# A change to a kernel

A Trainium2 kernel in raw Bass. Each change is traced through the code before it is run; then its result is given, and at the end why.

## The inputs

From the reference program:

~~~python
kernel_name = 'mk_flamingo_gated_d2_seqx_r4_d2bd43'
~~~

The reference program's inputs, by name, type and shape:

~~~text
x: float32 [128, 128, 256]
ctx_1024: float32 [128, 128, 256]
mask_BxSxS2_ik1: int32 [128, 128, 128]
g_xattn: float32 [2]
g_ffn: float32 [2]
L0_ffn_kernel: bfloat16 [256, 256]
L0_ffn_input_scale: float32 [1]
L0_ffn_kernel_scale: float32 [1]
L0_ffn_bias: bfloat16 [256]
L1_xattn_Wq: float32 [256, 256]
L1_xattn_bq: float32 [256]
L1_xattn_Wk: float32 [256, 256]
L1_xattn_bk: float32 [256]
L1_xattn_Wv: float32 [256, 256]
L1_xattn_bv: float32 [256]
L1_xattn_Wo: float32 [256, 256]
L1_xattn_bo: float32 [256]
L1_ffn_weight: float32 [256, 256]
L1_ffn_gamma: float32 [256]
L1_ffn_beta: float32 [256]
~~~

## The kernel

This version passes the check below. Parts that the changes do not touch are left out, as marked.

~~~python
from contextlib import ExitStack
import concourse.bass as bass
from concourse import mybir
FP32 = mybir.dt.float32
BF16 = mybir.dt.bfloat16
I32 = mybir.dt.int32
U32 = mybir.dt.uint32
ALU = mybir.AluOpType
ACT = mybir.ActivationFunctionType
AX = mybir.AxisListType
P = 128
D = 256
H = 16
DH = D // H
G = 4
HG = H // G
DC = D // P
VW = DH + 1
RING = 4
UNROLL = 2 * RING
EPS = 1e-5
SCALE = float(DH) ** -0.5
MASKED = -float(2 ** 100)
ROUND = 1.5 * 2.0 ** 23
F8_ROUND = 1.5 * 2.0 ** 20
F8_LEAST = 2.0 ** -6
F8_MOST = 448.0
F8_UP = 9.0 / 8.0 * 2.0 ** 119
# ... lines 29 to 32 left out
def build(nc, x, ctx, mask, g_xattn, g_ffn, f8_kernel, in_scale, kernel_scale, f8_bias,
          wq, bq, wk, bk, wv, bv, wo, bo, w_tern, gamma, beta, out):
    NB = x.shape[0]
# ... lines 36 to 42 left out
    with stack:
        def sb(name, shape, dt):
            return stack.enter_context(nc.sbuf_tensor(name, shape, dt))
# ... lines 46 to 49 left out
        X = sb("X", [P, NB * D], FP32)
        identf = sb("identf", [P, P], FP32)
        ident = sb("ident", [P, P], BF16)
        gate = sb("gate", [P, 4], FP32)
        scales = sb("scales", [P, 4], FP32)
        inv_sk = sb("inv_sk", [P, 1], FP32)
        f8_bias_bc = sb("f8_bias_bc", [P, D], BF16)
# ... lines 57 to 67 left out
        shift4 = sb("shift4", [P, NB], FP32)
        rstd4 = sb("rstd4", [P, NB], FP32)
        absmax = sb("absmax", [P, NB], FP32)
        U = [sb(f"U{n}", [P, 4, P], FP32)[:, :, :] for n in range(RING)]
        UM = [sb(f"UM{n}", [P, 4, 2, P], FP32)[:, :, :, :] for n in range(RING)]
        a_probs = [sb(f"probs{n}", [P, H // 2, P], FP32)[:, :, :] for n in range(2)]
        spare = sb("spare", [P, 4 * D], FP32)
        a_e = spare[:, 2 * D:4 * D]
        xn_T = sb("xn_T", [P, DC, 2, P], FP32)[:, :, :, :]
        xn_flat = xn_T.rearrange("p c b t -> p (c b t)")
        A_T_LAST = (NB - 14) // 2
# ... lines 79 to 84 left out
        V = [sb(f"V{n}", [P, H, VW], FP32) for n in range(RING)]
# ... lines 86 to 90 left out
        attn_T = sb("attn_T", [P, G, P], FP32)
# ... lines 92 to 94 left out
        nmax = sb("nmax", [P, H], FP32)
        rden = sb("rden", [P, H], FP32)
        attn = sb("attn", [P, D], FP32)
        ff_xy = sb("ff_xy", [P, 2, D], BF16)
        a_y = [sb(f"ff_y{n}", [P, 2, D], BF16)[:, :, :] for n in range(2)]
# ... lines 100 to 105 stand in the diff
        mask_b = [sb(f"mask_b{n}", [P, P], BF16)[:, :] for n in range(RING)]
        heads_eo = sb("heads_eo", [P, 2], FP32)
        a_stat = sb("a_stat", [P, 2, 4, 2], FP32)
        a_rstd = sb("a_rstd", [P, 2, 4], FP32)
        a_shift = sb("a_shift", [P, 2, 4], FP32)
        a_var = sb("a_var", [P, 4], FP32)
        zero_col = sb("zero_col", [P, 1], FP32)
        a_nmax = sb("a_nmax", [P, 2, H], FP32)
# ... lines 114 to 119 left out
        c_x = [a_probs[n // 2][:, n % 2 * HG:(n % 2 + 1) * HG, :].rearrange("p h t -> p (h t)") for n in range(RING)]
# ... lines 121 to 124 left out
        max_pair = ps("bank_max", [P, 2, HG, P], FP32)
        exp_pair = ps("bank_exp", [P, 2, HG, P], FP32)
        bank_max = [max_pair[:, n, :, :] for n in range(2)]
        bank_exp = [exp_pair[:, n, :, :] for n in range(2)]
        bank_t = [ps(f"bank_t{n}", [P, 512], FP32) for n in range(2)]
        bank_o = ps("bank_o", [P, 512], FP32)
        bank_m = ps("bank_m", [P, 512], FP32)
        bank_tb = [b[:, :].bitcast(BF16) for b in bank_t]
        bank_y = [b.rearrange("p h t -> p (h t)") for b in bank_max + bank_exp]
        bank_x = [b[:, :] for b in (*bank_t, bank_o, bank_m)]
# ... lines 135 to 137 left out
        bv_cols = attn_T[:, 0:DC, :]
# ... lines 139 to 169 left out
        a_v_made = sem("a_v_made")
# ... lines 171 to 174 left out
        a_probs_made = sem("a_probs_made")
        a_attn_made = sem("a_attn_made")
        a_attn_out = sem("a_attn_out")
        a_attn_back = sem("a_attn_back")
        a_attn_normed = sem("a_attn_normed")
        a_x_added = sem("a_x_added")
        a_fx_made = sem("a_fx_made")
        a_ff_scaled = sem("a_ff_scaled")
        a_grid_made = sem("a_grid_made")
        a_grid_added = sem("a_grid_added")
        a_fq_made = sem("a_fq_made")
        a_fq_Td = sem("a_fq_Td")
        a_fq_out = sem("a_fq_out")
        a_fy_made = sem("a_fy_made")
        a_y_out = sem("a_y_out")
        a_y_used = sem("a_y_used")
# ... lines 191 to 225 left out
        c_normed_v = sem("c_normed_v")
        c_normed_p = sem("c_normed_p")
        c_Td = sem("c_Td")
        c_out = sem("c_out")
        c_q_made = sem("c_q_made")
# ... lines 231 to 237 stand in the diff
        B_LO, B_HI = -7, NB + 8
        def step_of(run, i):
            run(i, i % UNROLL, lambda off: 0 <= i + off < NB)
        def both_passes(run_a, run_b, settle=lambda: None):
            for i in range(A_LO, A_ALONE):
                step_of(run_a, i)
                if i < 13:
                    settle()
            for i in range(A_ALONE, A_HI):
                step_of(run_a, i)
                settle()
                step_of(run_b, i - AB)
                settle()
            for i in range(B_ALONE, B_HI):
                step_of(run_b, i)
                if i < 9 or i >= NB - 8:
                    settle()
        def steps_c(run, lo, hi):
            for i in range(lo, hi):
                run(i, i % RING, lambda off: 0 <= i + off < NB // 2)
        def xs(b):
            return X[:, b * D:(b + 1) * D]
        def xs2(b):
            return X[:, b * D:(b + 2) * D]
# ... lines 262 to 266 left out
        def ctx_landed(b, again):
            return ctx_in[b % RING], 16 * (again * NB // RING + b // RING + 1)
        def sh_T_landed(b, again):
            return sh_T_in[b % 2], 16 * (again * NB // 2 + b // 2 + 1)
# ... lines 271 to 274 left out
        def upto(n):
            return min(max(n, 0), NB)
# ... lines 277 to 283 left out
        def _(sp):
            for tile, src in ((gate[:, 0:2], rows(g_xattn)), (gate[:, 2:4], rows(g_ffn)),
                              (scales[:, 0:1], rows(in_scale)), (scales[:, 1:2], rows(kernel_scale)),
                              (f8_bias_bc[:, :], rows(f8_bias)),
# ... lines 288 to 295 left out
                sp.dma_start(tile, src).then_inc(consts_in, 16)
            for n, w in enumerate((wq, wk, wv, wo, w_tern)):
                sp.dma_start(X[:, (NB - 10 + 2 * n) * D:(NB - 8 + 2 * n) * D].rearrange("p (c n) -> p c n", c=DC),
                             w.rearrange("(c p) n -> p c n", p=P)).then_inc(weights_in, 16)
            def step_a(i, k, live):
                if i == 13:
                    sp.wait_ge(tern_made, 1)
                if live(3):
                    if live(-1):
                        sp.wait_ge(a_v_made, i)
                    sp.dma_start(a_ctx[(k + 3) % RING], ctx_d[:, i + 3, :]).then_inc(ctx_in[(k + 3) % RING], 16)
                if live(7):
                    sp.dma_start(xs(i + 7), x_d[:, i + 7, :]).then_inc(x_in[(k + 7) % UNROLL], 16)
                if live(0):
# ... lines 310 to 315 stand in the diff
            def step_b(i, k, live):
                if live(4):
                    if i < 0:
                        sp.wait_ge(a_v_made, NB + i + 1)
                        sp.wait_ge(*ctx_T_landed(NB + i))
                    else:
                        sp.wait_ge(b_v_proj, i + 1)
                    sp.dma_start(a_ctx[k % RING], out_d[:, i + 4, :]).then_inc(ctx_in[k % RING], 16)
                if live(3):
                    if live(1):
                        sp.wait_ge(b_mask_made, i + 2)
                    sp.dma_start(mask_i[(k + 1) % 2], mask_d[:, i + 3, :]).then_inc(mask_in[(k + 1) % 2], 16)
                if live(0):
                    sp.wait_ge(b_mask_made, i + 1)
                    if live(-2):
                        sp.wait_ge(b_exp_seeded, 2 * i - 2)
                    sp.dma_start(mask_T[k % 2], mask_b[k % RING], transpose=True).then_inc(mask_T_in[k % 2], 16)
                    sp.wait_ge(b_shift_made, i + 1)
                    if live(-2):
# ... lines 335 to 344 stand in the diff
                sp.wait_ge(c_x_done, i + 1)
                sp.dma_start(out_d[:, 2 * i:2 * i + 2, :], x_view[:, 2 * i:2 * i + 2, :]).then_inc(stored[i % RING], 16)
            for n in range(RING):
                sp.wait_ge(stored[n], 16 * (NB // 2 // RING))
        @block.gpsimd
        def _(pool):
            own = [0]
            def mine(ins):
                own[0] += 1
                ins.then_inc(pool_own, 1)
            def settle():
                pool.wait_ge(pool_own, own[0])
            mine(nc.gpsimd.memset(ident[:, :], 0.0))
            mine(nc.gpsimd.memset(identf[:, :], 0.0))
            settle()
            for m in (ident, identf):
# ... lines 361 to 376 left out
            def step_a(i, k, live):
                odd = k % 2 == 1
                if odd and (live(3) or live(-5)):
# ... lines 380 to 382 left out
                    mine(nc.gpsimd.tensor_tensor(a_var[:, lo:hi], a_stat[:, s, lo:hi, 1],
                                                 eps_col[:, 0:1].broadcast_to([P, hi - lo]), ALU.add))
                    nc.gpsimd.tensor_tensor(a_shift[:, s, lo:hi], zero_col[:, 0:1].broadcast_to([P, hi - lo]),
                                            a_stat[:, s, lo:hi, 0], ALU.subtract).then_inc(a_stats_got, 1)
                    settle()
                    mine(nc.gpsimd.tensor_tensor(a_rstd[:, s, lo:hi], a_var[:, lo:hi],
                                                 eps_col[:, 1:2].broadcast_to([P, hi - lo]), ALU.pow))
                    settle()
                    nc.gpsimd.tensor_tensor(a_shift[:, s, lo:hi], a_shift[:, s, lo:hi], a_rstd[:, s, lo:hi], ALU.mult)\
                      .then_inc(a_norm, 1)
                if live(1):
                    s = (k + 1) % RING
                    pool.wait_ge(a_in_out, i + 2)
                    mine(nc.gpsimd.tensor_scalar(UM[s][:, :, 0, :], U[s][:, :, :], heads_eo[:, 0:1], 0.0,
# ... lines 397 to 406 stand in the diff
                    if live(-1):
# ... lines 408 to 413 stand in the diff
                    nc.gpsimd.tensor_tensor(grid_of, grid_of, a_e, ALU.add).then_inc(a_grid_added, 1)
            def step_b(i, k, live):
                odd = k % 2 == 1
                s = k // 2 % 2
                if odd and (live(5) or live(-7)):
                    lo, hi = 0 if live(-7) else 2, 4 if live(5) else 2
                    pool.wait_ge(b_stats, b_stats_by(i - 1))
                    mine(nc.gpsimd.tensor_tensor(a_var[:, lo:hi], a_stat[:, s, lo:hi, 1],
                                                 eps_col[:, 0:1].broadcast_to([P, hi - lo]), ALU.add))
                    nc.gpsimd.tensor_tensor(a_shift[:, s, lo:hi], zero_col[:, 0:1].broadcast_to([P, hi - lo]),
                                            a_stat[:, s, lo:hi, 0], ALU.subtract).then_inc(b_stats_got, 1)
                    settle()
                    mine(nc.gpsimd.tensor_tensor(a_rstd[:, s, lo:hi], a_var[:, lo:hi],
                                                 eps_col[:, 1:2].broadcast_to([P, hi - lo]), ALU.pow))
                    settle()
                    if live(-7):
                        mine(nc.gpsimd.tensor_tensor(rstd4[:, i - 7:i - 5], a_rstd[:, s, 0:2],
                                                     zero_col[:, 0:1].broadcast_to([P, 2]), ALU.add))
                        nc.gpsimd.tensor_tensor(shift4[:, i - 7:i - 5], a_shift[:, s, 0:2], a_rstd[:, s, 0:2],
                                                ALU.mult).then_inc(b_n2_ready, 1)
                    if live(5):
                        nc.gpsimd.tensor_tensor(a_shift[:, s, 2:4], a_shift[:, s, 2:4], a_rstd[:, s, 2:4], ALU.mult)\
                          .then_inc(b_n1_made, 1)
                if live(1):
                    if odd:
                        pool.wait_ge(b_qk_made, i + 3)
                    mine(nc.gpsimd.tensor_scalar(k_eo[(k + 1) % 2][:, :, 0, :], kT[(k + 1) % UNROLL], heads_eo[:, 0:1],
                                                 0.0, ALU.mult, ALU.add))
                    nc.gpsimd.tensor_scalar(k_eo[(k + 1) % 2][:, :, 1, :], kT[(k + 1) % UNROLL], heads_eo[:, 1:2], 0.0,
                                            ALU.mult, ALU.add).then_inc(b_masked, 1)
                if live(0):
                    for e in range(2):
                        mine(nc.gpsimd.tensor_scalar(q_eo[k % RING][:, :, e, :], qT[k % RING], heads_eo[:, e:e + 1], 0.0,
                                                     ALU.mult, ALU.add))
                    mine(nc.gpsimd.tensor_tensor(xs(i), xs(i), bo_bc[:, :], ALU.add))
                if live(-7):
                    pool.wait_ge(b_n2_made, i - 6)
                    mine(nc.gpsimd.tensor_tensor(n2[k % 2], n2[k % 2], gamma_bc[:, :], ALU.mult))
                    settle()
                    nc.gpsimd.tensor_tensor(n2[k % 2], n2[k % 2], beta_bc[:, :], ALU.add).then_inc(b_n2_scaled, 1)
                if live(0):
                    if live(-1):
                        pool.wait_ge(*sh_T_landed(i - 1, 1))
                    else:
                        pool.wait_ge(*sh_T_landed(NB - 1, 0))
                    pool.wait_ge(b_max_made, i + 1)
                    top_of_shift(k % 2).then_inc(b_shift_made, 1)
            both_passes(step_a, step_b, settle)
            pool.drain().then_inc(pass_end, 1)
            pool.wait_ge(pass_end, 5)
            def step_c(i, k, live):
                if live(3):
                    if live(-1):
                        pool.wait_ge(c_Td, i)
                    for n in range(2):
                        b = 2 * i + 6 + n
                        nc.gpsimd.tensor_scalar(c_x[(k + 3) % RING][:, n * D:(n + 1) * D], xs(b), col(rstd4, b),
                                                col(shift4, b), ALU.mult, ALU.add).then_inc(c_normed_p, 1)
            steps_c(step_c, 0, NB // 2)
        @block.scalar
        def _(act):
            act.wait_ge(consts_in, 16 * CONSTS)
            nc.scalar.activation(gate[:, :], gate[:, :], ACT.Tanh).then_inc(gates_made, 1)
            for n in range(4):
                act.wait_ge(set_w_T, n + 1)
                nc.scalar.activation(wT[n][:, :, :].rearrange("p c n -> p (c n)"), bank_t[n % 2][:, :], ACT.Copy)\
                  .then_inc(set_w_out, 1)
            act.wait_ge(set_w_T, 5)
            nc.scalar.activation(tern[:, :, :].rearrange("p c n -> p (c n)"), bank_t[0][:, :], ACT.Copy)\
              .then_inc(tern_made, 1)
            def attn_copy():
                return nc.scalar.activation(attn_T[:, :, :].rearrange("p g t -> p (g t)"), bank_o[:, :], ACT.Copy)
            def exp_of(n):
                return nc.scalar.activation(a_probs[n], exp_pair[:, :, :, :].rearrange("p i h t -> p (i h) t"), ACT.Exp,
                                            scale=SCALE)
            def normed(dst, b, s, n):
                return nc.scalar.activation(dst, xs(b), ACT.Identity, bias=a_shift[:, s, n:n + 1],
                                            scale=a_rstd[:, s, n:n + 1])
            def step_a(i, k, live):
                odd = k % 2 == 1
                if odd and live(2):
                    normed(a_xn[1], i + 2, (k // 2 + 1) % 2, 3).then_inc(a_xn_made, 1)
                if not odd and live(-5):
                    normed(ff_xy[:, 1, :], i - 5, (k + 7) // 2 % 2, 1).then_inc(a_fx_made, 1)
                if live(-2):
                    act.wait_ge(a_scores, 2 * (i - 2) + 1)
                    exp_of(1).then_inc(a_probs_made, 1)
                if live(1):
                    if live(-3):
                        act.wait_ge(*ctx_T_landed(i - 3))
# ... lines 504 to 515 stand in the diff
                        act.wait_ge(a_fq_made, p)
                    elif p >= 2:
                        act.wait_ge(a_fq_made, p - 1)
                    act.wait_ge(a_fx_made, p + 1)
                    nc.scalar.activation(a_t(p), ff_xy[:, :, :].rearrange("p b n -> p (b n)"), ACT.Copy,
                                         scale=scales[:, 2:3]).then_inc(a_ff_scaled, 1)
# ... lines 522 to 527 stand in the diff
                    if live(-7):
                        act.wait_ge(a_ff_scaled, (i - 7) // 2 + 1)
# ... lines 530 to 542 stand in the diff
                                            ACT.Copy)
            def step_b(i, k, live):
                odd = k % 2 == 1
                if live(5) and not live(4):
                    act.wait_ge(b_primed, 1)
# ... lines 548 to 553 left out
                if not odd and live(4):
# ... lines 555 to 557 left out
                if live(-7):
                    if odd:
# ... lines 560 to 562 left out
                    nc.scalar.activation(n2[k % 2], xs(i - 7), ACT.Identity, bias=col(shift4, i - 7),
                                         scale=col(rstd4, i - 7)).then_inc(b_n2_made, 1)
# ... lines 565 to 567 left out
                if live(-3):
                    act.wait_ge(b_cn_Td, i - 2)
                    nc.scalar.activation(cn_nT.rearrange("p c t -> p (c t)"), bank_t[1][:, D:2 * D], ACT.Copy)\
                      .then_inc(b_cn_out, 1)
                if live(1):
                    act.wait_ge(b_v_proj, i + 2)
                    nc.scalar.activation(V[(k + 1) % RING][:, :, 0:DH],
                                         bank_m[:, 0:D].rearrange("p (h d) -> p h d", d=DH), ACT.Copy)\
# ... lines 576 to 581 left out
                if live(4):
                    act.wait_ge(b_in_Td, i + 5)
                    nc.scalar.activation(xn_T[:, :, k % 2, :], bank_t[0][:, 0:D].rearrange("p (c t) -> p c t", c=DC),
                                         ACT.Copy).then_inc(b_in_out, 1)
                if live(-2):
                    act.wait_ge(b_attn_made, i - 1)
                    attn_copy().then_inc(b_attn_out, 1)
            both_passes(step_a, step_b)
            act.drain().then_inc(pass_end, 1)
            act.wait_ge(pass_end, 5)
            def step_c(i, k, live):
                if live(0):
                    act.wait_ge(c_Td, i + 1)
                    for c in range(DC):
                        last = nc.scalar.activation(c_f[k][:, c, :, :],
                                                    bank_x[k].rearrange("p (b c t) -> p c b t", b=2, c=DC)[:, c],
                                                    ACT.Identity, bias=gb_T[:, 1, c:c + 1], scale=gb_T[:, 0, c:c + 1])
                    last.then_inc(c_out, 1)
                if i < 0:
                    nc.scalar.activation(c_x[(k + 3) % RING][:, 0:D], xs(2 * i + 6), ACT.Identity,
                                         bias=col(shift4, 2 * i + 6), scale=col(rstd4, 2 * i + 6))\
                      .then_inc(c_normed, 1)
            steps_c(step_c, -3, NB // 2)
        @block.vector
        def _(vec):
            own = [0]
            def mine(ins):
                own[0] += 1
                ins.then_inc(vec_own, 1)
                return own[0]
# ... lines 612 to 618 stand in the diff
                return a_stats_done[0]
            def edge():
                settle()
                vec.wait_ge(a_stats, a_stats_done[0])
                if b_stats_done[0]:
                    vec.wait_ge(b_stats, b_stats_done[0])
            def b_stat_of(ins):
                b_stats_done[0] += 1
                ins.then_inc(b_stats, 1)
                return b_stats_done[0]
            mine(v.memset(ones, 1.0))
            mine(v.memset(a_stat[:, :, :, :], 1.0))
            mine(v.memset(bank_o[:, :], 0.0))
            vec.wait_ge(consts_in, 16 * CONSTS)
            v.tensor_copy(bv_cols, bv_T[:, :].rearrange("p (c o) -> p c o", o=1).broadcast_to([P, DC, P]))\
             .then_inc(bv_made, 1)
            mine(v.reciprocal(scales[:, 2:3], scales[:, 0:1]))
            mine(v.reciprocal(inv_sk[:, :], scales[:, 1:2]))
            mine(v.tensor_tensor(scales[:, 3:4], scales[:, 0:1], scales[:, 1:2], ALU.mult))
            settle()
            mine(v.tensor_scalar(scales[:, 3:4], scales[:, 3:4], 1.0 / (F8_UP * F8_DOWN), None, ALU.mult))
            vec.wait_ge(ident_made, 2)
            eo = identf[:, :].rearrange("p (a e d) -> p a e d", e=2, d=DH)
            for e in range(2):
                mine(v.tensor_reduce(heads_eo[:, e:e + 1], eo[:, :, e, :], axis=AX.XY, op=ALU.max))
            def round_f8(dst, t, e):
                mine(v.tensor_scalar(e.bitcast(U32), t.bitcast(U32), EXPONENT, None, ALU.bitwise_and))
                settle()
                mine(v.tensor_scalar(e, e, F8_LEAST, F8_ROUND, ALU.max, ALU.mult))
                settle()
                mine(v.tensor_tensor(t, t, e, ALU.add))
                settle()
                return v.tensor_tensor(dst, t, e, ALU.subtract)
            for c in range(DC):
                mine(v.tensor_scalar(ff_t[:, :], f8_w[:, c, :], inv_sk[:, :], None, ALU.mult))
                settle()
                mine(round_f8(attn[:, :], ff_t[:, :], ff_e[:, :]))
                settle()
                mine(v.scalar_tensor_tensor(ff_e[:, :], attn[:, :], -1.0, attn[:, :], ALU.mult, ALU.max))
# ... lines 658 to 660 left out
                mine(v.reciprocal(ff_t[:, :], ff_e[:, :]))
                mine(v.tensor_scalar(attn[:, :], attn[:, :], F8_DOWN, None, ALU.mult))
                settle()
                mine(v.scalar_tensor_tensor(f8_w[:, c, :], ff_t[:, :], 0.0, attn[:, :], ALU.mult, ALU.add))
                settle()
            vec.wait_ge(weights_in, 16 * 5)
            wt = X[:, (NB - 2) * D:NB * D]
            absw = scratch2[:, 2 * D:4 * D]
            mine(v.scalar_tensor_tensor(absw, wt, -1.0, wt, ALU.mult, ALU.max))
# ... lines 670 to 672 left out
            mine(v.tensor_scalar(nmax[:, 1:2], bank_m[:, 0:1], 1.0 / (D * D), THRESHOLD, ALU.mult, ALU.mult))
            settle()
            mine(v.tensor_scalar(nmax[:, 2:3], nmax[:, 1:2], -1.0, None, ALU.mult))
# ... lines 676 to 679 left out
            mine(v.tensor_tensor(kept, absw, kept, ALU.mult))
# ... lines 681 to 687 left out
            mine(v.tensor_scalar(nmax[:, 5:6], bank_m[:, 1:2], 1.0, None, ALU.max))
            settle()
            mine(v.reciprocal(nmax[:, 6:7], nmax[:, 5:6]))
            settle()
            mine(v.tensor_tensor(alpha[:, :], bank_m[:, 2:3], nmax[:, 6:7], ALU.mult))
            vec.wait_ge(gates_made, 1)
            vec.wait_ge(bv_out, 1)
            mine(v.tensor_tensor(bo_bc[:, :], max_pair[:, 0, 0:2, :].rearrange("p h t -> p (h t)"), bo_bc[:, :], ALU.add))
            settle()
            mine(v.tensor_scalar(bo_bc[:, :], bo_bc[:, :], gate[:, 1:2], None, ALU.mult))
# ... lines 698 to 705 stand in the diff
                return v.tensor_reduce(a_nmax[:, k2, n * H // 2:(n + 1) * H // 2],
                                       max_pair[:, :, :, :].rearrange("p i h t -> p (i h) t"), axis=AX.X,
                                       op=ALU.max, negate=True)
# ... lines 709 to 760 stand in the diff
            def max_seed(ring):
                return v.tensor_copy(max_pair[:, :, :, :].rearrange("p i h t -> p (i h) t"),
                                     mask_b[ring].rearrange("p (o t) -> p o t", o=1).broadcast_to([P, H // 2, P]))
            def step_b(i, k, live):
                odd = k % 2 == 1
# ... lines 766 to 768 left out
                if live(-4):
                    vec.wait_ge(b_y_made, i - 3)
                    v.scalar_tensor_tensor(xs(i - 4), bank_m[:, D:2 * D], gate[:, 1:2], xs(i - 4),
                                           ALU.mult, ALU.add).then_inc(b_y_added, 1)
                if live(-5):
                    vec.wait_ge(b_y_added, i - 4)
                    n_f = b_stat_of(v.bn_stats(st6_b[n][:, 6:12], xs(i - 5)))
                if live(7):
                    n_bn = b_stat_of(v.bn_stats(st6_b[n][:, 0:6], xs(i + 7)))
# ... lines 778 to 782 left out
                if live(-3):
                    vec.wait_ge(b_attn_back, i - 2)
                    mine(v.reciprocal(rden[:, :], bank_oh[:, :, DH]))
                    settle()
                    attn_scaled().then_inc(b_attn_normed, 1)
                if live(1):
                    vec.wait_ge(*mask_landed(i + 1))
                    v.tensor_scalar(mask_b[(k + 1) % RING], mask_i[(k + 1) % 2], 0.0, MASKED,
                                    ALU.is_equal, ALU.mult).then_inc(b_mask_made, 1)
                def biased(pair, part):
                    return v.tensor_tensor(pair.rearrange("p c b t -> p c (b t)"),
                                           bank_t[0][:, :].rearrange("p (c n) -> p c n", c=DC),
                                           bqk_T[:, part * DC:(part + 1) * DC].rearrange("p (c o) -> p c o", o=1)
                                           .broadcast_to([P, DC, 2 * P]), ALU.add)
                if odd and live(1) or not odd and live(2):
                    vec.wait_ge(b_qk_proj, i + 3)
                    (biased(k_pair[(k + 1) // 2 % RING], 1) if odd else biased(q_pair[(k + 2) // 2 % 2], 0))\
                        .then_inc(b_qk_made, 1)
                if odd and (live(7) or live(-5)) and (live(3) or live(-9)) and not live(0):
# ... lines 802 to 821 left out
            vec.wait_ge(b_n2_used, NB)
            mine(v.tensor_reduce(nmax[:, 0:1], absmax[:, :], axis=AX.X, op=ALU.max))
            settle()
            v.tensor_copy(spread, nmax[:, 0:1].broadcast_to([P, P])).then_inc(scale_in, 1)
            vec.wait_ge(scale_all, 1)
            mine(v.tensor_reduce(nmax[:, 1:2], bank_t[0][:, 0:P], axis=AX.X, op=ALU.max))
            settle()
            mine(v.tensor_scalar(nmax[:, 2:3], nmax[:, 1:2], 1e-8, 1.0 / QMAX, ALU.max, ALU.mult))
            settle()
            mine(v.reciprocal(nmax[:, 3:4], nmax[:, 2:3]))
            mine(v.tensor_tensor(nmax[:, 4:5], nmax[:, 2:3], alpha[:, :], ALU.mult))
            settle()
            mine(v.tensor_scalar(rstd4[:, :], rstd4[:, :], nmax[:, 3:4], None, ALU.mult))
            mine(v.tensor_scalar(shift4[:, :], shift4[:, :], nmax[:, 3:4], None, ALU.mult))
            mine(v.tensor_scalar(gb_T[:, 1, :], gb_T[:, 1, :], nmax[:, 3:4], None, ALU.mult))
# ... lines 837 to 839 left out
            def step_c(i, k, live):
                if live(0):
                    vec.wait_ge(c_out, i + 1)
                    v.tensor_scalar(c_qT[k].rearrange("p c b t -> p (c b t)"), c_f[k].rearrange("p c b t -> p (c b t)"),
                                    ROUND, ROUND, ALU.add, ALU.subtract).then_inc(c_q_made, 1)
                if live(-1):
                    vec.wait_ge(c_y_made, i)
                    v.scalar_tensor_tensor(xs2(2 * i - 2), bank_y[(k + 3) % RING],
                                           nmax[:, 4:5], xs2(2 * i - 2), ALU.mult, ALU.add).then_inc(c_x_done, 1)
                if i < 0:
                    v.tensor_scalar(c_x[(k + 3) % RING][:, D:2 * D], xs(2 * i + 7), col(rstd4, 2 * i + 7),
                                    col(shift4, 2 * i + 7), ALU.mult, ALU.add).then_inc(c_normed_v, 1)
            steps_c(step_c, -3, NB // 2 + 1)
        @block.tensor
        def _(pe):
# ... lines 855 to 857 left out
            def weight_T(n):
                w = X[:, (NB - 10 + 2 * n) * D:(NB - 8 + 2 * n) * D]
                for ic in range(DC):
                    for oc in range(DC):
                        last = nc.tensor.transpose(
                            bank_t[n % 2][:, (ic * DC + oc) * P:(ic * DC + oc + 1) * P],
                            w[:, oc * D + ic * P:oc * D + (ic + 1) * P], identf[:, :])
# ... lines 865 to 870 left out
            mm(bank_m[:, 0:1], ones, nmax[:, 0:1], start=True, stop=True).then_inc(tern_tot, 1)
            pe.wait_ge(tern_sum, 2)
            mm(bank_m[:, 1:3], ones, nmax[:, 3:5], start=True, stop=True).then_inc(tern_tot, 1)
            pe.wait_ge(set_w_out, 4)
            weight_T(4)
            pe.wait_ge(bv_made, 1)
            for c in range(DC):
                last = mm(max_pair[:, 0, 0:2, :].rearrange("p h t -> p (h t)"), bv_cols[:, c, :], woT[:, c, :],
# ... lines 879 to 889 stand in the diff
                    if r == 3 and masked:
                        pe.wait_ge(a_masked, masked)
                    last = mm(exp_pair[:, r % 2, :, :], ones_b[32 * r:32 * r + 32, :],
                              sh_T[ring][32 * r:32 * r + 32, :], start=start, stop=False, skip_group_check=True)
# ... lines 894 to 900 left out
            def weigh(k4, n, c, j):
                r, e = 2 * n + j // 2, j % 2
                return mm(bank_o[32 * j:32 * j + VW, (2 * c + n) * P:(2 * c + n + 1) * P],
                          V[k4][:, 8 * c + 2 * r + e, :], a_probs[n][:, r % 2 * HG + 2 * c + e, :],
                          start=True, stop=True)
            def fill_a(i, n, k, live):
                now = (U[k % RING][:, 0:DC], UM[k % RING][:, DC:2 * DC])
                before = (U[(k + 2) % RING][:, DC:2 * DC], UM[(k + 2) % RING][:, 0:DC])
                lo, hi = 2 * n, 2 * (1 - n)
                if live(-2):
                    if n == 1:
# ... lines 912 to 917 stand in the diff
                for c in range(DC):
                    if live(0):
                        if c == 0 and n + 2 * i > 0:
                            pe.wait_ge(a_max_made, 2 * i + n)
                        max_mm(lo, c, now, True)
                        last = max_mm(lo + 1, c, now, True)
                        if c == DC - 1:
                            last.then_inc(a_max_scores, 1)
                    if live(-2):
                        exp_mm(hi, c, before)
                        last = exp_mm(hi + 1, c, before)
                        if c == DC - 1:
                            last.then_inc(a_scores, 1)
# ... lines 931 to 939 stand in the diff
                    for n in range(DC):
                        nc.tensor.transpose(bank_t[0][:, n * P:(n + 1) * P], a_xn[(k + 1) % 2][:, n * P:(n + 1) * P],
                                            identf[:, :])
                    pe.wait_ge(*ctx_landed(i + 1, 0))
                    for n in range(DC):
# ... lines 945 to 950 stand in the diff
                        for c in range(DC):
# ... lines 952 to 979 stand in the diff
                lo, hi = 2 * n, 2 * (1 - n)
                for c in range(DC):
                    if live(0):
                        if c == 0:
# ... lines 984 to 993 left out
                if live(-2):
                    if n == 0:
                        pe.wait_ge(*sh_T_landed(i - 2, 1))
                    add_shift(n, k % 2, False).then_inc(b_scores, 1)
# ... lines 998 to 1003 stand in the diff
                    last.then_inc(b_primed, 1)
                if live(0) and not live(-3):
                    pe.wait_ge(b_masked, i + 1)
                if live(-2) and not live(2):
                    pe.wait_ge(b_shift_made, i - 1)
                fill_b(i, 0, k, live)
                if live(-3):
                    pe.wait_ge(b_attn_out, i - 2)
                    attn_transposes(i + 1 if odd and live(1) else None).then_inc(b_attn_back, 1)
                elif odd and live(1):
# ... lines 1014 to 1017 left out
                def project_pair(w, src):
                    for n in range(DC):
                        for c in range(DC):
                            if n == 1 and c == 0 and live(-1):
                                pe.wait_ge(b_shift_made, i)
                            last = mm(bank_t[0][:, n * D:(n + 1) * D].rearrange("p (b t) -> p b t", b=2),
                                      w[:, c, n * P:(n + 1) * P], src(c), start=c == 0, stop=c == DC - 1)
                    last.then_inc(b_qk_proj, 1)
                if odd and live(1):
                    project_pair(wkT, lambda c: ctx_pair[(k + 1) // 2 % 2][:, :, c, :])
                elif not odd and live(2):
                    project_pair(wqT, lambda c: xn_T[:, c, :, :])
                fill_b(i, 1, k, live)
                if live(-3):
                    pe.wait_ge(b_attn_normed, i - 2)
                    for c in range(DC):
                        if c == 1 and live(4):
                            pe.wait_ge(b_xn_made, i + 5)
                        last = nc.tensor.transpose(bank_t[1][:, D + c * P:D + (c + 1) * P], attn[:, c * P:(c + 1) * P],
                                                   identf[:, :])
                    last.then_inc(b_cn_Td, 1)
                if odd and live(1) or not odd and live(2):
                    pe.wait_ge(b_qk_made, i + 3)
                if live(4):
                    if not live(-3):
                        pe.wait_ge(b_xn_made, i + 5)
                    for c in range(DC):
                        last = nc.tensor.transpose(bank_t[0][:, c * P:(c + 1) * P], a_xn[k % 2][:, c * P:(c + 1) * P],
                                                   identf[:, :])
# ... lines 1047 to 1049 left out
                if live(1) and not live(-2) and (k + AB) % 2 == 1:
                    pe.wait_ge(a_y_out, (i + AB - 9) // 2 + 1)
                if live(1):
                    for c in range(DC):
                        last = mm(bank_m[:, 0:D], ctx_T[(k + 1) % RING][:, c, :], wvT[:, c, :],
                                  start=c == 0, stop=c == DC - 1)
                    last.then_inc(b_v_proj, 1)
                if live(-2):
                    for c in range(DC):
                        for j in range(HG):
# ... lines 1060 to 1079 left out
            nc.tensor.transpose(bank_t[0][:, 0:P], spread, identf[:, :]).then_inc(scale_all, 1)
# ... lines 1081 to 1121 left out
~~~

## The check

Each version is built for the chip and then run in the instruction-level simulator with its race detector on. The run must end, and the outputs must be finite and agree with the reference within bounds. A version can fail by a data race, a semaphore race, a deadlock, NaN or inf, wrong values, a read of memory that it has not written, or a refusal by the build. The simulator fills memory that was never written with NaN and refuses most reads of bytes that still belong to an earlier tile.

## Change 1, to the kernel above

~~~diff
--- before.py
+++ after.py
@@ -100,6 +100,7 @@
         n2 = [t.rearrange("p b n -> p (b n)").bitcast(FP32) for t in a_y]
         ff_t, ff_e = n2
         ff_qq = sb("ff_qq", [P, 2, D], BF16)
+        ff_qT = sb("ff_qT", [P, 2 * DC, P], BF16)
         ff_qT2 = sb("ff_qT2", [P, 2 * DC, P], BF16)
         cn_nT = ff_xy[:, :, :].rearrange("p c n -> p (c n)").bitcast(FP32).rearrange("p (c t) -> p c t", c=DC)
         mask_i = [sb(f"mask_i{n}", [P, P], I32)[:, :] for n in range(2)]
@@ -231,7 +232,7 @@
         c_y_made = sem("c_y_made")
         c_x_done = sem("c_x_done")
         stored = [sem(f"stored{n}") for n in range(RING)]
-        A_LO, A_HI = -7, NB + 9
+        A_LO, A_HI = -7, NB + 11
         A_ALONE = NB - 1
         AB = A_ALONE + 7
         B_ALONE = A_HI - AB
@@ -310,6 +311,13 @@
                     sp.wait_ge(a_in_out, i + 1)
                     sp.dma_start(out_d[:, i, :], U[k % RING][:, DC:2 * DC, :].rearrange("p c t -> p (c t)"))\
                       .then_inc(ctx_T_out[k % RING], 16)
+                if k % 2 == 0 and live(-8):
+                    sp.wait_ge(a_fq_made, (i - 8) // 2 + 1)
+                    if live(-10):
+                        sp.wait_ge(a_fq_out, (i - 10) // 2 + 1)
+                    sp.dma_start(ff_qT[:, :, :], ff_qq[:, :, :].rearrange("p b n -> p (b n)"), transpose=True)\
+                      .then_inc(a_fq_Td, 16)
+                if live(0):
                     sp.wait_ge(a_shift_made, i + 1)
                     sp.dma_start(sh_T[k % 2].rearrange("p (b t) -> p b t", b=4), sh, transpose=True)\
                       .then_inc(sh_T_in[k % 2], 16)
@@ -335,10 +343,7 @@
                         sp.wait_ge(b_scores, 2 * i - 2)
                     sp.dma_start(sh_T[k % 2].rearrange("p (b t) -> p b t", b=4), sh, transpose=True)\
                       .then_inc(sh_T_in[k % 2], 16)
-            for i in range(A_LO, A_HI):
-                step_of(step_a, i)
-            for i in range(B_LO, B_HI):
-                step_of(step_b, i)
+            both_passes(step_a, step_b)
             sp.drain().then_inc(pass_end, 1)
             sp.wait_ge(pass_end, 5)
             for i in range(NB // 2):
@@ -397,10 +402,9 @@
                                                  ALU.mult, ALU.add))
                     nc.gpsimd.tensor_scalar(UM[s][:, :, 1, :], U[s][:, :, :], heads_eo[:, 1:2], 0.0,
                                             ALU.mult, ALU.add).then_inc(a_masked, 1)
-                if live(-3):
-                    pool.wait_ge(a_attn_normed, i - 2)
-                    nc.gpsimd.tensor_tensor(xs(i - 3), xs(i - 3), attn[:, :], ALU.add).then_inc(a_x_added, 1)
                 if live(1):
+                    if live(-3):
+                        pool.wait_ge(a_attn_made, i - 2)
                     nc.gpsimd.tensor_scalar(V[s][:, :, 0:DH], a_ctx[s].rearrange("p (h d) -> p h d", d=DH),
                                             gate[:, 0:1], 0.0, ALU.mult, ALU.add).then_inc(a_v_made, 1)
                 if live(0):
@@ -408,6 +412,9 @@
                         pool.wait_ge(*sh_T_landed(i - 1, 0))
                     pool.wait_ge(a_max_made, 2 * i + 2)
                     top_of_shift(k % 2).then_inc(a_shift_made, 1)
+                if live(-3):
+                    pool.wait_ge(a_attn_normed, i - 2)
+                    nc.gpsimd.tensor_tensor(xs(i - 3), xs(i - 3), attn[:, :], ALU.add).then_inc(a_x_added, 1)
                 if odd and live(-7):
                     pool.wait_ge(a_grid_made, (i - 7) // 2 + 1)
                     grid_of = a_t((i - 7) // 2)
@@ -504,12 +511,16 @@
                     act.wait_ge(a_in_Td, i + 2)
                     nc.scalar.activation(U[(k + 1) % RING][:, :, :].rearrange("p c t -> p (c t)"), bank_t[0][:, :],
                                          ACT.Copy).then_inc(a_in_out, 1)
+                if live(-3):
+                    act.wait_ge(a_attn_made, i - 2)
+                    attn_copy().then_inc(a_attn_out, 1)
                 if odd and live(-9):
-                    if live(-13):
-                        act.wait_ge(a_y_used, (i - 13) // 2 + 1)
-                    act.wait_ge(a_fy_made, (i - 9) // 2 + 1)
-                    nc.scalar.activation(a_y[(k + 7) // 2 % 2].rearrange("p b n -> p (b n)"), bank_m[:, :],
-                                         ACT.Copy, scale=scales[:, 3:4]).then_inc(a_y_out, 1)
+                    act.wait_ge(a_fq_Td, 16 * ((i - 9) // 2 + 1))
+                    if live(-11):
+                        act.wait_ge(a_fy_made, (i - 11) // 2 + 1)
+                    nc.scalar.activation(ff_qT2[:, :, :].rearrange("p c t -> p (c t)"),
+                                         ff_qT[:, :, :].rearrange("p c t -> p (c t)"),
+                                         ACT.Copy, scale=F8_UP).then_inc(a_fq_out, 1)
                 if not odd and live(-6):
                     p = (i - 6) // 2
                     if p > A_T_LAST:
@@ -522,6 +533,12 @@
                 if live(-2):
                     act.wait_ge(a_scores, 2 * (i - 2) + 2)
                     exp_of(0).then_inc(a_probs_made, 1)
+                if odd and live(-9):
+                    if live(-13):
+                        act.wait_ge(a_y_used, (i - 13) // 2 + 1)
+                    act.wait_ge(a_fy_made, (i - 9) // 2 + 1)
+                    nc.scalar.activation(a_y[(k + 7) // 2 % 2].rearrange("p b n -> p (b n)"), bank_m[:, :],
+                                         ACT.Copy, scale=scales[:, 3:4]).then_inc(a_y_out, 1)
                 if odd and (live(3) or live(-5)):
                     act.wait_ge(a_norm, (i + 3) // 2 + 1)
                 if odd and live(-5):
@@ -530,13 +547,6 @@
                     normed(ff_xy[:, 0, :], i - 5, k // 2 % 2, 0)
                 if not odd and live(2):
                     normed(a_xn[0], i + 2, (k // 2 + 1) % 2, 2).then_inc(a_xn_made, 1)
-                if not odd and live(-8):
-                    act.wait_ge(a_fq_Td, (i - 8) // 2 + 1)
-                    nc.scalar.activation(ff_qT2[:, :, :].rearrange("p c t -> p (c t)"), bank_tb[1][:, 4 * P:8 * P],
-                                         ACT.Copy, scale=F8_UP).then_inc(a_fq_out, 1)
-                if live(-2):
-                    act.wait_ge(a_attn_made, i - 1)
-                    attn_copy().then_inc(a_attn_out, 1)
             def exp_seed(ring):
                 return nc.scalar.activation(exp_pair[:, :, :, :].rearrange("p i h t -> p (i h) t"),
                                             mask_T[ring].rearrange("p (o t) -> p o t", o=1).broadcast_to([P, H // 2, P]),
@@ -612,7 +622,7 @@
             def settle(n=None):
                 vec.wait_ge(vec_own, own[0] if n is None else n)
             v = nc.vector
-            a_stats_done, b_stats_done = [0], [0]
+            a_stats_done, b_stats_done, n_y = [0], [0], [0]
             def a_stat_of(ins):
                 a_stats_done[0] += 1
                 ins.then_inc(a_stats, 1)
@@ -698,8 +708,9 @@
             settle()
             v.tensor_tensor(alpha[:, :], alpha[:, :], gate[:, 3:4], ALU.mult).then_inc(setup_done, 1)
             bank_oh = bank_o[:, :].rearrange("p (h c) -> p h c", h=H)
-            def attn_scaled():
-                return v.tensor_tensor(attn[:, :].rearrange("p (h d) -> p h d", d=DH), bank_oh[:, :, 0:DH],
+            bank_ah = bank_t[1][:, :].rearrange("p (h c) -> p h c", h=H)
+            def attn_scaled(bank=bank_oh):
+                return v.tensor_tensor(attn[:, :].rearrange("p (h d) -> p h d", d=DH), bank[:, :, 0:DH],
                                        rden[:, :].rearrange("p (h o) -> p h o", o=1).broadcast_to([P, H, DH]),
                                        ALU.mult)
             def max_of(n, k2):
@@ -709,52 +720,51 @@
             def step_a(i, k, live):
                 odd = k % 2 == 1
                 s, n = (k + 1) // 2 % 2, (k + 1) % 2
-                y = a_y[(k + 6) // 2 % 2]
+                y = a_y[(k + 5) // 2 % 2]
                 if live(0):
                     vec.wait_ge(a_max_scores, 2 * i + 1)
                     max_of(0, k % 2).then_inc(a_max_made, 1)
-                if live(-3):
-                    vec.wait_ge(a_attn_back, i - 2)
-                    n_rden = mine(v.reciprocal(rden[:, :], bank_oh[:, :, DH]))
                 if live(5):
                     vec.wait_ge(*x_landed(i + 5))
                     n_bn = a_stat_of(v.bn_stats(st6[:, :], xs(i + 5)))
-                if live(-3):
-                    settle(n_rden)
-                    attn_scaled().then_inc(a_attn_normed, 1)
                 if odd and (live(5) or live(-3)) and (live(1) or live(-7)) and not live(0):
                     vec.wait_ge(a_stats_got, (i + 1) // 2 + 1)
                 if live(5):
                     vec.wait_ge(a_stats, n_bn)
                     a_stat_of(v.bn_aggr(a_stat[:, s, 2 + n, :], st6[:, :]))
                 if not odd and live(-8):
-                    if live(-10) and not live(0):
-                        vec.wait_ge(a_fq_Td, (i - 10) // 2 + 1)
+                    if live(-10):
+                        vec.wait_ge(a_fq_Td, 16 * ((i - 10) // 2 + 1))
                     vec.wait_ge(a_grid_added, (i - 8) // 2 + 1)
                     v.tensor_tensor(ff_qq[:, :, :].rearrange("p b n -> p (b n)"), a_t((i - 8) // 2), a_e,
                                     ALU.subtract)\
                      .then_inc(a_fq_made, 1)
+                if odd and live(-11):
+                    vec.wait_ge(a_y_out, (i - 11) // 2 + 1)
+                    n_y[0] = mine(v.tensor_tensor(y, y, f8_bias_bc[:, :].rearrange("p (b n) -> p b n", b=1)
+                                                  .broadcast_to([P, 2, D]), ALU.add))
                 if live(0):
                     vec.wait_ge(a_max_scores, 2 * i + 2)
                     max_of(1, k % 2).then_inc(a_max_made, 1)
+                if live(-3):
+                    vec.wait_ge(a_attn_back, i - 2)
+                    n_rden = mine(v.reciprocal(rden[:, :], bank_ah[:, :, DH]))
+                    settle(n_rden)
+                    attn_scaled(bank_ah).then_inc(a_attn_normed, 1)
                 if odd and live(-7):
                     vec.wait_ge(a_ff_scaled, (i - 7) // 2 + 1)
                     n_e = mine(v.tensor_scalar(a_e.bitcast(U32), a_t((i - 7) // 2).bitcast(U32), EXPONENT, None,
                                                ALU.bitwise_and))
-                if not odd and live(-10):
-                    vec.wait_ge(a_y_out, (i - 10) // 2 + 1)
-                    n_y = mine(v.tensor_tensor(y, y, f8_bias_bc[:, :].rearrange("p (b n) -> p b n", b=1)
-                                               .broadcast_to([P, 2, D]), ALU.add))
+                if odd and live(-7):
+                    settle(n_e)
+                    v.tensor_scalar(a_e, a_e, F8_LEAST, F8_ROUND, ALU.max, ALU.mult).then_inc(a_grid_made, 1)
+                if not odd and live(-12):
+                    settle(n_y[0])
+                    v.scalar_tensor_tensor(xs2(i - 12), y.rearrange("p b n -> p (b n)"), gate[:, 2:3],
+                                           xs2(i - 12), ALU.mult, ALU.add).then_inc(a_y_used, 1)
                 if live(-3):
                     vec.wait_ge(a_x_added, i - 2)
                     n_bn = a_stat_of(v.bn_stats(st6f[:, :], xs(i - 3)))
-                if odd and live(-7):
-                    settle(n_e)
-                    v.tensor_scalar(a_e, a_e, F8_LEAST, F8_ROUND, ALU.max, ALU.mult).then_inc(a_grid_made, 1)
-                if not odd and live(-10):
-                    settle(n_y)
-                    v.scalar_tensor_tensor(xs2(i - 10), y.rearrange("p b n -> p (b n)"), gate[:, 2:3],
-                                           xs2(i - 10), ALU.mult, ALU.add).then_inc(a_y_used, 1)
                 if live(-3):
                     vec.wait_ge(a_stats, n_bn)
                     a_stat_of(v.bn_aggr(a_stat[:, s, n, :], st6f[:, :]))
@@ -879,11 +889,11 @@
                           start=c == 0, stop=c == DC - 1)
             last.then_inc(bv_out, 1)
             pe.wait_ge(setup_done, 1)
-            def attn_transposes(ctx_of=None):
+            def attn_transposes(ctx_of=None, to=bank_o):
                 for g in range(G):
                     if ctx_of is not None and g >= 2:
                         pe.wait_ge(*ctx_landed(ctx_of + g - 2, 1))
-                    last = nc.tensor.transpose(bank_o[:, g * P:(g + 1) * P], attn_T[:, g, :], identf[:, :])
+                    last = nc.tensor.transpose(to[:, g * P:(g + 1) * P], attn_T[:, g, :], identf[:, :])
                 return last
             def add_shift(n, ring, start, masked=0):
                 for r in (2 * (1 - n), 2 * (1 - n) + 1):
@@ -912,6 +922,8 @@
                         pe.wait_ge(a_probs_made, 2 * (i - 2) + 1)
                     else:
                         pe.wait_ge(*sh_T_landed(i - 2, 0))
+                    if n == 0 and live(-3):
+                        pe.wait_ge(a_probs_made, 2 * (i - 3) + 2)
                     add_shift(n, k % 2, True, i + 1 if live(0) and n == 0 else 0)
                 elif live(0):
                     pe.wait_ge(a_masked, i + 1)
@@ -931,9 +943,6 @@
             def step_a(i, k, live):
                 odd = k % 2 == 1
                 fill_a(i, 0, k, live)
-                if live(-3):
-                    pe.wait_ge(a_attn_out, i - 2)
-                    attn_transposes().then_inc(a_attn_back, 1)
                 if live(1):
                     s = (k + 1) % RING
                     pe.wait_ge(a_xn_made, i + 2)
@@ -945,6 +954,26 @@
                         last = nc.tensor.transpose(bank_t[0][:, (DC + n) * P:(DC + n + 1) * P],
                                                    a_ctx[s][:, n * P:(n + 1) * P], identf[:, :])
                     last.then_inc(a_in_Td, 1)
+                if live(-3):
+                    pe.wait_ge(a_probs_made, 2 * (i - 3) + 2)
+                    for c in range(DC):
+                        for j in range(HG):
+                            last = weigh((k + 1) % RING, 0, c, j)
+                    last.then_inc(a_attn_made, 1)
+                fill_a(i, 1, k, live)
+                if live(-3):
+                    pe.wait_ge(a_attn_out, i - 2)
+                    if live(-4):
+                        pe.wait_ge(a_attn_normed, i - 3)
+                    attn_transposes(to=bank_t[1]).then_inc(a_attn_back, 1)
+                if live(-2):
+                    for c in range(DC):
+                        for j in range(HG):
+                            if c == 0 and j == 0:
+                                pe.wait_ge(a_probs_made, 2 * (i - 2) + 1)
+                            if c == 0 and j == 1:
+                                pe.wait_ge(a_v_made, i - 1)
+                            weigh((k + 2) % RING, 1, c, j)
                 if odd and live(-9):
                     pe.wait_ge(a_fq_out, (i - 9) // 2 + 1)
                     for b in range(2):
@@ -952,28 +981,6 @@
                             last = mm(bank_m[:, b * D:(b + 1) * D], ff_qT2[:, DC * b + c, :], f8_w[:, c, :],
                                       start=c == 0, stop=c == DC - 1)
                     last.then_inc(a_fy_made, 1)
-                fill_a(i, 1, k, live)
-                if live(-2):
-                    if live(-3):
-                        pe.wait_ge(a_attn_normed, i - 2)
-                    if not live(0):
-                        pe.wait_ge(a_v_made, i - 1)
-                if live(-2):
-                    for c in range(DC):
-                        for j in range(HG):
-                            weigh((k + 2) % RING, 1, c, j)
-                if not odd and live(-8):
-                    pe.wait_ge(a_fq_made, (i - 8) // 2 + 1)
-                    for n in range(2 * DC):
-                        last = nc.tensor.transpose(bank_tb[1][:, (4 + n) * P:(5 + n) * P],
-                                                   ff_qq[:, n // DC, n % DC * P:(n % DC + 1) * P], ident[:, :])
-                    last.then_inc(a_fq_Td, 1)
-                if live(-2):
-                    pe.wait_ge(a_probs_made, 2 * (i - 2) + 2)
-                    for c in range(DC):
-                        for j in range(HG):
-                            last = weigh((k + 2) % RING, 0, c, j)
-                    last.then_inc(a_attn_made, 1)
             def fill_b(i, n, k, live):
                 now = (qT[k % RING], k_eo[k % 2])
                 before = (kT[(k + 6) % UNROLL], q_eo[(k + 2) % RING])
@@ -998,6 +1005,7 @@
             def step_b(i, k, live):
                 odd = k % 2 == 1
                 if live(5) and not live(4):
+                    pe.wait_ge(a_probs_made, 2 * NB)
                     for b in bank_max + bank_exp:
                         last = mm(b, ident[:, :], ident[:, :].rearrange("p (o t) -> p o t", o=1)
                                   .broadcast_to([P, HG, P]), start=True, stop=True, skip_group_check=True)
~~~

### Trace

1. The diff, hunk by hunk.
 - `ff_qT`: a new SBUF tile, [128, 4, 128] bf16, 1 KiB per partition.
 - `A_HI` goes from NB+9 to NB+11, so `B_ALONE = A_HI - AB` goes from 3 to 5.
 - SP `step_a`: a DMA transpose `ff_qq` -> `ff_qT`, with `a_fq_Td` += 16.
 - SP loops become `both_passes`.
 - Pool: `x_added` moves after `top_of_shift`; the V write gains a wait on `a_attn_made`.
 - ACT: `attn_copy` for block i-3 moves to mid-step; the `ff_qT2` copy moves to odd steps and reads `ff_qT`; `y_out` comes after `exp_of(0)`.
 - Vector: `bank_ah` is bank_t[1]; normalising comes after `max_of(1)`; the bias add goes to odd i (live(-11)), the use of y to even i (live(-12)).
 - PE: `attn_transposes(to=bank_t[1])`; weigh(0) moves a step later; fy moves to the step's end; the PE fq transposes go; a new `a_probs_made` wait is added at n == 0; `b_primed` waits for `2 * NB`.

2. FF transpose, pair p. Vector makes `ff_qq` at i=2p+8, after `a_fq_Td` >= 16p. SP at the same i waits `a_fq_made` >= p+1, then `a_fq_out` >= p (the old `ff_qT` has been read). ACT at i=2p+9 waits `a_fq_Td` >= 16(p+1) and `a_fy_made` >= p, so `ff_qT2` is free. PE at 2p+9 waits `a_fq_out` >= p+1.
 - p=0: SP at i=8 skips the second wait; ACT at 9 needs 16. p=1: Vector at 10 needs 16; SP at 10 needs `a_fq_out` 1, from ACT step 9. The last p=NB/2-1: SP at NB+6, ACT at NB+7.
 - Only one transfer uses `a_fq_Td` at a time, since transfer p follows `a_fq_out` p, which followed the full 16p. The 16-increment rule of the Trainium skill's DMA page therefore holds. All transposes printed are issued from SP, hence one stream. dtype is 2-byte, 128 partitions, SBUF destination: legal, in the same operand form as `sh_T`. Block n lands as `ff_qT[:, n, :]`, the layout the PE transposes gave.

3. Can SP's new waits in `step_a` block what feeds them? At even i, SP waits for Vector's fq of step i before it issues `sh_T(i)`. Vector needs `a_max_scores` 2i+1, from `fill_a(i,0)`, which needs `sh_T(i-2)` and `a_masked` i+1 (pool step i-1), plus `a_grid_added` from pool step i-1. That pool step waits `sh_T_landed(i-2)`. Nothing needs `sh_T(i)`, so the chain is acyclic.

4. Interleaving on SP. At i=NB-1 it starts step_b(-7). PE step_b(1), at i=NB+7, waits `a_y_out` for the last pair; that needs the SP transpose at NB+6, issued before step_b(0). At NB+5, `a_y_out` needs the transpose at NB+4. Running A to its end before B was not necessary, and the interleaved order supplies each one in time. B's context loads start at b=-4 (i=NB+2), after A's last context load, so `ctx_in` counts keep their order.

5. One middle step i across the engines.
 - PE: fill_a(i,0), in-transposes, weigh(0) for i-3, fill_a(i,1), attn transposes, weigh(1) for i-2, fy.
 - ACT: exp_of(1), in copy, attn_copy (`a_attn_made` i-2), fq copy, exp_of(0), y_out.
 - Vector: max 0, fq, y bias, max 1, attn normalise, grid, y use, wait `a_x_added`.
 - Pool: mask, V (`a_attn_made` i-2), shift (`a_max_made` 2i+2), x_added, grid.
 fill_a(i,1) needs exp_of(1) and max 0, both earlier. The transposes need `a_attn_out` i-2, and ACT reaches it after `a_in_Td` and `a_attn_made`, both issued before fill_a(i,1). ACT's y_out needs fy, which needs this step's fq copy, earlier on ACT. Pool's grid needs `a_grid_made`, issued by Vector before it waits on `a_x_added`. No cycle appears.

6. bank_o. weigh(1) for i-2 follows PE's wait on `a_attn_out` i-2, so ACT has finished reading block i-3. weigh(0) for i-3 at step i follows the `a_attn_out` wait of step i-1. Both parts are written before `a_attn_made`: at i=3, n=1 columns came at i=2 and n=0 columns now. Rows 17..31 of each quadrant come from `memset(bank_o, 0.0)`, so the full-bank copy is finite. Each weigh is start and stop, so cleared `has_written` bits harm no open sum.

7. bank_t[1]. Four fp32 transposes fill 512 columns, one bank. PE waits `a_attn_normed` i-3 before overwriting, and Vector waits `a_attn_back` i-2 before reading. The old fq transposes, which shared this bank, are gone. A's last use is i=NB+2; B's first printed use is live(-3), i=NB+9.

8. Probabilities and exp banks. exp_of(0) at step i overwrites `a_probs[0]`; its wait on `a_scores` 2(i-2)+2 follows weigh(0) of i-3 on PE. exp_of(1) follows fill_a(i,0), after weigh(1) of step i-1. The exp banks need exp_of(0) of i-3 finished before fill_a(i,0): the new `a_probs_made, 2 * (i - 3) + 2` covers that. After i=NB+1 the priming matmuls of step_b(-5) overwrite the banks, and `2 * NB` is exactly the count made in ACT step NB+1.

9. V. Pool writes slot i+1 ≡ i-3 after `a_attn_made` i-2; weigh(1) of that block came a step earlier on PE. On the read side, weigh(1)'s first matmul (c=0, j=0) precedes `pe.wait_ge(a_v_made, i - 1)`, which sits at j == 1. Does the first matmul read V(i-2) unordered? Pool makes it in step i-3. While live(0), fill_a(i,0) waited `a_masked` i+1, from pool step i-1, later in each core's order. At i=NB and NB+1, PE waited `sh_T_landed(i-2)`, whose DMA followed `a_shift_made` i-1 from pool step i-2. Each Q7 core takes its shares in order, as the Trainium skill's GPSIMD page describes, and an instruction completes when all eight are done; the write is finished either way.

10. y buffers. ACT writes index p at i=2p+9 ((k+7)//2); Vector at 2p+11 and 2p+12 uses (k+5)//2, also p mod 2. ACT's `a_y_used` >= p-1 covers pair p-2, used at 2p+8. `settle(n_y[0])` orders bias before use. The last use is i=NB+10, inside A_HI. B's `bn_stats` reads xs(j) at i=NB-1+j, after the even step at or below j+12 for NB of 13 or more; the waits in lines 766 to 768 are left out.

11. bank_m. fy p follows `a_fq_out` p, which now follows y_out p-1 on ACT's queue. At i=NB+7 it also follows ACT's copy of V in step_b(0), whose matmul preceded it. PE step_b at odd b waits for the y_out of that step before projecting V.

12. attn and attn_T. Vector rewrites attn after having waited `a_x_added` of the previous step. attn_copy at step i follows PE's transposes of step i-1 through `a_attn_made`. The `a_stats` increments per step are unchanged, so pool's counts still match.

13. Space grows by 1 KiB. The total cannot be formed, with several tiles left out.

14. Weighing: no printed line breaks. The riskiest access is the first weigh(1) matmul reading V ahead of its explicit wait, closed by `pe.wait_ge(a_masked, masked)` while live(0) and by `sh_T_landed(i - 2, 0)` at the tail. What remains is the unseen SBUF total and the omitted B waits. The forecast is a pass.

Verdict before the run: it passes the check (chance of passing: 79 in 100).

### Result

The version passed the check.

## Why change 1 passed

A near version failed with a data race:

~~~text
RaceCondition: Single-core race (core 0)
WRITE(V0) without proper synchronization with prior op READ(V0) which is PE instruction #99, but this WRITE is only synchronized with PE instructions through #98.
Prior Instruction I-19334 :  PE Matmult wait:S[a_probs_made]>=2 out=[dt.float32@bank_o_set:[[512, 17], [1, 128]]] in=[dt.float32@probs0_set:[[1024, 128], [1, 128]], dt.float32@V0_set:[[272, 128], [1, 17]]] start_tensor_calc=True stop_tensor_calc=True tile_size=(128, 32) tile_position=(0, 0) 
[cut]
~~~

From that version to this one:

~~~diff
--- before.py
+++ after.py
@@ -404,4 +404,6 @@
                                             ALU.mult, ALU.add).then_inc(a_masked, 1)
                 if live(1):
+                    if live(-3):
+                        pool.wait_ge(a_attn_made, i - 2)
                     nc.gpsimd.tensor_scalar(V[s][:, :, 0:DH], a_ctx[s].rearrange("p (h d) -> p h d", d=DH),
                                             gate[:, 0:1], 0.0, ALU.mult, ALU.add).then_inc(a_v_made, 1)
~~~

The riskiest point is the reuse of a V slot. The change moves `weigh((k + 1) % RING, 0, c, j)` for block i-3 into PE step i. In that same step Pool writes `V[s]` with `s = (k + 1) % RING` for block i+1, which is the same slot.

In the earlier kernel, Pool executed `pool.wait_ge(a_attn_normed, i - 2)` before this write. That wait followed every weigh of block i-3, which PE had finished issuing in step i-1. The change moves that wait behind the write and puts `pool.wait_ge(a_attn_made, i - 2)` before it. The increment sits on the last `weigh(…, 0, …)`, and weigh(1) of the block was issued a step earlier, so all reads of the slot are covered.

The near version lacks exactly those two lines. Its message names a PE read of V0 with `a_probs_made` >= 2 and tile (0, 0): weigh(0) of block 0 at i=3, c=0, j=0. The write is likely Pool's block 4 at i=3. It is ordered only through #98, likely the last in-transpose, which reaches Pool through `a_in_out`.

The rule comes from the message and the code: a write must be ordered after every earlier read of its bytes. A chip run of either version: not run.

The trace in hindsight. The forecast was right. Step 9 decided it: Pool "writes slot i+1 ≡ i-3 after `a_attn_made` i-2", with weigh(1) of that block issued a step earlier. The near run shows that the check fails without this wait. Step 14 ranked another access as riskiest, the first weigh(1) reading V, which step 9 had also closed.



Step 10 rested on left-out lines for B's waits, step 7 on printed uses only, and step 13 formed no space total. The pass settles for the check that the 1 KiB fits and that the unseen waits suffice.

To carry over. When a read of a ring slot moves a step later and the wait that guarded its reuse moves behind the next write, find the wait that now stands before that write and check that its increment comes only once the last read has completed.
